# A change to a kernel

A Trainium2 kernel in raw Bass. Each change is traced through the code before it is run; then its result is given, and at the end why.

## The inputs

The reference program's inputs, by name, type and shape:

~~~text
L0_attn_hidden_states: float32 [8, 256, 256]
L0_attn_Wi: float32 [256, 256]
L0_attn_Wf: float32 [256, 256]
L0_attn_Wg: float32 [256, 256]
L0_attn_g_norm_weight: float32 [256]
L0_attn_Wo: float32 [256, 256]
L0_ffn_gate_w: float32 [8, 256]
L0_ffn_router_bias: float32 [8]
L0_ffn_W1: float32 [8, 256, 176]
L0_ffn_W3: float32 [8, 256, 176]
L0_ffn_W2: float32 [8, 176, 256]
L0_ffn_sw1: float32 [352, 256]
L0_ffn_sw3: float32 [352, 256]
L0_ffn_sw2: float32 [256, 352]
L1_attn_Wq: float32 [256, 256]
L1_attn_bq: float32 [256]
L1_attn_Wk: float32 [256, 256]
L1_attn_bk: float32 [256]
L1_attn_Wv: float32 [256, 256]
L1_attn_bv: float32 [256]
L1_attn_Wo: float32 [256, 256]
L1_attn_bo: float32 [256]
L1_ffn_gate_w: float32 [256, 16]
L1_ffn_expert_bias: float32 [16]
L1_ffn_shared_gate_w: float32 [256, 128]
L1_ffn_shared_up_w: float32 [256, 128]
L1_ffn_shared_down_w: float32 [128, 256]
L1_ffn_experts_gate_up: float32 [16, 256, 256]
L1_ffn_experts_down: float32 [16, 128, 256]
~~~

## The kernel

This version passes the check below. Parts that the changes do not touch are left out, as marked.

~~~python
import numpy as np
import concourse.bass as bass
from concourse import mybir
from contextlib import ExitStack
F32 = mybir.dt.float32
F16 = mybir.dt.float16
I32 = mybir.dt.int32
ALU = mybir.AluOpType
ACT = mybir.ActivationFunctionType
AX = mybir.AxisListType
P = 128
D = 256
KD = D // P
R = 8
B, S = 8, 256
BT = S // P
T = B * S
NTT = T // P
GT = 4
NG = NTT // GT
GW = GT * P
EPS = 1e-5
HEADS = 4
HD = D // HEADS
SCORE_SCALE = 0.5
BIG = 1.0e30
def turns(tiles, q):
    return len(range(q, tiles, R))
class Moe:
    def __init__(self, experts, hidden, shared):
        self.E, self.H, self.SH = experts, hidden, shared
        self.TILES = (2 * T + (P - 1) * experts) // P
        parts = -(-hidden // P)
        assert hidden % parts == 0
        self.KH = [hidden // parts] * parts
        self.KS = [min(P, shared - k) for k in range(0, shared, P)]
MOE0 = Moe(8, 176, 352)
MOE1 = Moe(16, 128, 128)
MAXE = 16
Q = 32
def macaron_kernel(nc, a, out):
    ctx = ExitStack()
    with ctx:
        def sb(name, shape, dt=F32):
            return ctx.enter_context(nc.sbuf_tensor(name, shape, dt))
        def sem(name):
            return ctx.enter_context(nc.semaphore(name))
        X = sb("X", [P, NTT, D])
        XT = sb("XT", [P, KD, T])
        XN = sb("XN", [P, NTT, D])
# ... lines 51 to 61 left out
        LAYERS = {}
# ... lines 63 to 89 left out
        ARENA = 14400
        arena = sb("arena", [P, ARENA])
        class Carve:
            def __init__(self):
                self.at = 0
# ... lines 95 to 170 left out
        xTb = c(2, KD, S)
# ... lines 172 to 175 left out
        bank = [ctx.enter_context(nc.psum_tensor(f"bank{i}", [P, 512], F32)) for i in range(8)]
        x_rows = nc.dram_tensor("slot_rows", (MOE1.TILES * P, D), F32, kind="Internal").ap()
        y_rows = {n: nc.dram_tensor(n + "_result_rows", (2 * T + L["m"].TILES * P, D), F32, kind="Internal").ap()
# ... lines 179 to 184 left out
        for n in ("f0", "h", "f1", "a"):
            if n in LAYERS:
                L = LAYERS[n]
# ... lines 188 to 202 left out
        def load_now(eng, name):
            for dst, src in dict(order)[name]:
                full = dst[tuple(slice(None) for _ in dst.shape)]
                eng.dma_start(full, src).then_inc(loads[name][0], 16)
        def loaded(eng, name):
            eng.wait_ge(*loads[name])
# ... lines 209 to 213 left out
            def __init__(self, of, start):
                self.sem, self.start = of, start
            def __call__(self, n):
                return self.sem, self.start + n
        made, left_at = {}, {}
        def count(name, total):
            if name not in made:
                made[name], left_at[name] = sem(name), 0
            got = Count(made[name], left_at[name])
            left_at[name] += total
            return got
        ROUTE_STEPS = 50
# ... lines 226 to 259 left out
        def known(j):
            return isinstance(j, int)
        def after(j, n):
            return not known(j) or j >= n
        def rounds(eng, tiles, body, more=0, ahead=None):
            ahead = ahead or (lambda j, n: None)
            turned = (tiles - 2 * R) // R
            rest = 2 * R - 2 + turned * R
            ahead(0, 2 * R - 2)
            for j in range(2 * R - 2):
                body(j, j % R, j // R)
            with eng.Fori(1, turned + 1) as i:
                ahead(R * i + R - 2, R)
                for u in range(R - 2, 2 * R - 2):
                    body(R * i + u, u % R, i + u // R)
            ahead(rest, tiles - rest)
            for j in range(rest, tiles + more):
                body(j, j % R, j // R)
        def sequences(eng, body):
            body(0, 0)
            body(1, 1)
            with eng.Fori(1, B // 2 - 1) as i:
                body(2 * i, 0)
                body(2 * i + 1, 1)
            body(B - 2, 0)
            body(B - 1, 1)
        def before(b, c):
            return (b, c - 1) if c else (b - 1, KD - 1)
        block = ctx.enter_context(nc.Block())
        @block.sync
        def _(sp):
            x_dram = a["x"].rearrange("(g t p) d -> g p t d", g=NG, p=P)
            def load_x(g):
                sp.dma_start(X[:, g * GT:(g + 1) * GT, :], x_dram[g]).then_inc(x_in[g], 16)
# ... lines 294 to 310 left out
            for n, s in enumerate(stages):
# ... lines 312 to 316 left out
                def load_rows(j, q, r):
                    if after(j, R):
                        sp.wait_ge(*s["r_xT_psum"](j - R + 1))
                    sp.dma_start(xs[q], x_rows[bass.ds(j * P, P), :]).then_inc(s["row_in"][q].sem, 16)
# ... lines 321 to 344 left out
            def scatter(dst, idx, src, done):
                pool.indirect_dma_start(out=dst, out_offset=bass.IndirectOffsetOnAxis(ap=idx, axis=0),
                                        in_=src, in_offset=None).then_inc(done.sem, 16)
            def copy_sequence(s, b):
                pool.wait_ge(*s["xT"](BT * (b + 1)))
                if b >= 2:
                    pool.wait_ge(*s["v_psum"](b - 1))
                pool.tensor_copy(xTb[:, b % 2], XT[:, :, b * S:(b + 1) * S]).then_inc(s["xTb"].sem, 1)
# ... lines 353 to 372 left out
        def _(act):
            act.wait_ge(eps_set, 1)
            def stdev(s, g):
                act.wait_ge(*s["aggr"](g + 1))
                act.activation(sd[:, bass.ds(g * GT, GT)], mv[:, bass.ds(g * GT, GT), 1], ACT.Sqrt,
                               bias=epsc[:, :]).then_inc(s["stdev"].sem, 1)
            def normalise(s, g):
                stdev(s, g)
                act.wait_ge(*s["shift"](g + 1))
                for i in range(GT * g, GT * (g + 1)):
                    act.activation(XN[:, i, :], X[:, i, :], ACT.Identity, scale=rs[:, i:i + 1],
                                   bias=shift[:, i:i + 1]).then_inc(s["xn"].sem, 1)
            def copy_xT(s, g, t, banks=2):
                act.wait_ge(*s["xT_psum"](GT * g + t + 1))
                act.activation(XT[:, :, bass.ds((GT * g + t) * P, P)],
                               bank[t % banks][:, 0:D].rearrange("p (k n) -> p k n", k=KD),
                               ACT.Copy).then_inc(s["xT"].sem, 1)
            def mixture(s):
                L = LAYERS[s["kind"]]
                m = L["m"]
                nk = len(m.KS)
                def logits(g):
                    act.wait_ge(*s["rl_psum"](g + 1))
                    act.activation(lgT, bank[6][:, 0:P], ACT.Copy).then_inc(s["rl_copied"].sem, 1)
                def shared_silu(first, end):
                    for n in range(first, end):
                        kp = m.KS[n % nk]
                        act.wait_ge(*s["up"](n + 1))
                        if n >= 2:
                            act.wait_ge(*s["hid"](n - 1))
                        act.activation(f_sg[n % 2][0:kp, :], bank[2 + n % 2][0:kp, :], ACT.Silu).then_inc(s["silu"].sem, 1)
# ... lines 404 to 412 left out
                def xT(j, q, r):
                    act.wait_ge(*s["r_xT_psum"](j + 1))
                    if after(j, 2):
                        act.wait_ge(*s["r_up"](j - 1))
                    act.activation(xsT[q % 2], bank[q % 2][:, 0:D].rearrange("p (k n) -> p k n", k=KD),
                                   ACT.Copy).then_inc(s["r_xT"].sem, 1)
                def silu(j, q, r):
                    act.wait_ge(*s["r_up"](j + 1))
                    if after(j, 2):
                        act.wait_ge(*s["r_hid"](j - 1))
                    act.activation(sg[q % 2][:, 0:m.H], bank[2 + q % 2][:, 0:m.H], ACT.Silu).then_inc(s["r_silu"].sem, 1)
                def y(j, q, r):
                    act.wait_ge(*s["r_down"](j + 1))
                    if after(j, R):
                        act.wait_ge(*s["y_out"][q](16 * r))
                    act.activation(ys[q], bank[6 + q % 2][:, 0:D], ACT.Copy).then_inc(s["r_y"].sem, 1)
                def step(j, q, r):
                    if not known(j) or j < m.TILES:
                        silu(j, q, r)
                    if not known(j) or j + 2 < m.TILES:
                        xT(j + 2, (q + 2) % R, None)
                    if after(j, 2):
                        y(j - 2, (q - 2) % R, r if q >= 2 else r - 1)
                xT(0, 0, 0)
# ... lines 437 to 461 left out
                def mean_squares(half):
                    act.wait_ge(*s["ms_psum"](2 * half + 2))
                    act.activation(g_ms[:, 2 * GT * half:2 * GT * (half + 1)], bank[1][:, 2 * GT * half:2 * GT * (half + 1)],
                                   ACT.Sqrt, scale=1.0 / D, bias=epsc[:, :]).then_inc(s["ms"].sem, 1)
                def second(g):
                    for c in range(KD):
                        n = KD * g + c
                        act.wait_ge(*s["scan"](n + 1))
                        if g:
                            act.wait_ge(*s["t"](n - KD + 1))
                        act.activation(g_so[c], g_o[c], ACT.Sigmoid).then_inc(s["so"].sem, 1)
# ... lines 473 to 485 left out
            def attention(s):
                def copy_group(g):
                    for t in range(GT):
                        copy_xT(s, g, t, banks=1)
                def queries(b, side):
                    act.wait_ge(*s["q_psum"](b + 1))
                    for c in range(KD):
                        act.activation(qT[:, side, c, :], bank[1][:, c * S:(c + 1) * S], ACT.Identity,
                                       bias=abq[:, c:c + 1]).then_inc(s["q"].sem, 1)
                def keys(b, side):
                    act.wait_ge(*s["k_psum"](b + 1))
                    for c in range(KD):
                        act.activation(kT[:, side, c, :], bank[1][:, c * S:(c + 1) * S], ACT.Identity,
                                       bias=abk[:, c:c + 1]).then_inc(s["k"].sem, 1)
                def exps(b, c):
                    for h in range(2):
                        n = HEADS * b + 2 * c + h
                        act.wait_ge(*s["nm"](n + 1))
                        if after(b, 1) or c:
                            act.wait_ge(*s["pT_psum"](n - 1))
                        for q in range(BT):
                            act.activation(pm[h][:, q, :], bank[2 + h][:, q * S:(q + 1) * S], ACT.Exp,
                                           scale=SCORE_SCALE, bias=nm[h][:, q:q + 1],
                                           accum_out=sm[h][:, q:q + 1]).then_inc(s["exp"].sem, 1)
                def copy_pT(b, c):
                    act.wait_ge(*s["pT_psum"](HEADS * b + 2 * c + 1))
                    if after(b, 1) or c:
                        act.wait_ge(*s["f_psum"](KD * b + c))
                    act.activation(pT[0], bank[4][:, :].rearrange("p (k n) -> p k n", k=2),
                                   ACT.Copy).then_inc(s["pT0"].sem, 1)
                def features(b, c, side):
                    act.wait_ge(*s["f_psum"](KD * b + c + 1))
                    act.activation(fT[:, side, c, :], bank[6][:, c * S:(c + 1) * S], ACT.Copy).then_inc(s["fT"].sem, 1)
                def step(b, side):
                    for c in range(KD):
                        pb, pc = before(b, c)
                        back = (after(b, 1) or c) and (not known(b) or pb < B)
                        if back:
                            copy_pT(pb, pc)
                        if known(b) and b < 2:
                            copy_xT(s, 2 + b, 2 * c, banks=1)
                        if not known(b) or b < B:
                            exps(b, c)
                        if c == 0 and (not known(b) or b + 1 < B):
                            queries(b + 1, 1 - side)
                        if c == 1 and (not known(b) or b + 1 < B):
                            keys(b + 1, 1 - side)
                        if back:
                            features(pb, pc, side if c else 1 - side)
                        if known(b) and b < 2:
                            copy_xT(s, 2 + b, 2 * c + 1, banks=1)
# ... lines 537 to 554 left out
        def _(pe):
            loaded(pe, "const")
            def transpose_x(s, g, t, banks=2):
                i = GT * g + t
                pe.wait_ge(*s["xn"](i + 1))
                if i >= banks:
                    pe.wait_ge(*s["xT"](i - banks + 1))
                for k in range(KD):
                    last = pe.transpose(bank[t % banks][:, k * P:(k + 1) * P], XN[:, i, k * P:(k + 1) * P], ident[:, :])
                last.then_inc(s["xT_psum"].sem, 1)
            def mixture(s):
                L = LAYERS[s["kind"]]
                m = L["m"]
                E, nk = m.E, len(m.KS)
                def logits_back(g):
                    pe.wait_ge(*s["rl_copied"](g + 1))
                    pe.transpose(bank[7][:, g * P:(g + 1) * P], lgT, ident[:, :]).then_inc(s["lg_psum"].sem, 1)
                def logits(g):
                    pe.wait_ge(*s["xT"](GT * (g + 1)))
                    for k in range(KD):
                        for t in range(GT):
                            last = pe.matmul(bank[6][t * Q:(t + 1) * Q, 0:P], L["router"][:, k, :],
                                             XT[:, k, (GT * g + t) * P:(GT * g + t + 1) * P],
                                             start=(k == 0), stop=(k == KD - 1))
                    last.then_inc(s["rl_psum"].sem, 1)
# ... lines 580 to 590 left out
                def shared_down(g):
                    pe.wait_ge(*s["hid"](nk * (g + 1)))
                    for t in range(GT):
                        i = GT * g + t
                        if i >= 2:
                            pe.wait_ge(*s["shared_added"](i - 1))
                        for c, kp in enumerate(m.KS):
                            last = pe.matmul(bank[6 + i % 2][:, 0:D], f_HT[g % 3][0:kp, c, t * P:(t + 1) * P],
                                             L["s2"][0:kp, c, :], start=(c == 0), stop=(c == nk - 1))
                        last.then_inc(s["down"].sem, 1)
# ... lines 601 to 611 left out
                def slot_tokens():
                    pe.wait_ge(*s["marks"](2))
                    for k in range(2):
                        for i in range(NTT):
                            last = pe.matmul(bank[1][:, k * m.TILES:(k + 1) * m.TILES], f_lo16[k][:, i, :],
                                             f_tok16[k][:, i, 0:m.TILES], start=(i == 0), stop=(i == NTT - 1))
                    last.then_inc(s["map_psum"].sem, 1)
# ... lines 619 to 636 left out
                def xT(j, q, r):
                    pe.wait_ge(*s["row_in"][q](16 * (r + 1)))
                    if after(j, 2):
                        pe.wait_ge(*s["r_xT"](j - 1))
                    for k in range(KD):
                        last = pe.transpose(bank[q % 2][:, k * P:(k + 1) * P], xs[q][:, k * P:(k + 1) * P], ident[:, :])
                    last.then_inc(s["r_xT_psum"].sem, 1)
                held = {}
                def experts(j, n):
                    back = 2 if after(j, 2) else 0
                    _, held["e"] = nc.values_load_multi_w_load_instructions(
                        f_eid[0:1, bass.ds(j - back, n + back)], engines=(mybir.EngineType.PE,), min_val=0, max_val=E - 1,
                        skip_runtime_bounds_check_because="the vector engine has limited them to the experts")
                    held["first"] = j if known(j) else R - 2
                    held["back"] = back
                def expert(j, q, ago):
                    at = j - held["first"] if known(j) else (q + ago - held["first"]) % R - ago
                    return held["e"][at + held["back"]]
                def up(j, q, r):
                    e = expert(j, q, 0)
                    pe.wait_ge(*s["r_xT"](j + 1))
                    if after(j, 2):
                        pe.wait_ge(*s["r_hid"](j - 1))
                    for k in range(KD):
                        last = pe.matmul(bank[2 + q % 2][:, 0:2 * m.H], xsT[q % 2][:, k, :],
                                         L["w13"][:, k, bass.ds(e, 1), :], start=(k == 0), stop=(k == KD - 1))
                    last.then_inc(s["r_up"].sem, 1)
                def hid(j, q, r):
                    pe.wait_ge(*s["r_hid"](j + 1))
                    if after(j, 2):
                        pe.wait_ge(*s["r_hT"](j - 1))
                    for k, kp in enumerate(m.KH):
                        last = pe.transpose(bank[4 + q % 2][0:kp, k * P:(k + 1) * P],
                                            hh[q % 2][:, k * kp:(k + 1) * kp], ident[:, :])
                    last.then_inc(s["r_hT_psum"].sem, 1)
                def down(j, q, r):
                    e = expert(j, q, 2)
                    pe.wait_ge(*s["r_hT"](j + 1))
                    if after(j, 2):
                        pe.wait_ge(*s["r_y"](j - 1))
                    for k, kp in enumerate(m.KH):
                        last = pe.matmul(bank[6 + q % 2][:, 0:D], hT[q % 2][0:kp, k, :],
                                         L["w2"][k][:, bass.ds(e, 1), :], start=(k == 0), stop=(k == len(m.KH) - 1))
                    last.then_inc(s["r_down"].sem, 1)
                def step(j, q, r):
                    if not known(j) or j < m.TILES:
                        up(j, q, r)
                    if not known(j) or j + 2 < m.TILES:
                        xT(j + 2, (q + 2) % R, r if q < R - 2 else r + 1)
                    if after(j, 1) and (not known(j) or j - 1 < m.TILES):
                        hid(j - 1, (q - 1) % R, None)
                    if after(j, 2):
                        down(j - 2, (q - 2) % R, None)
                loaded(pe, s["kind"] + "_experts")
# ... lines 691 to 696 left out
                def transpose_group(g):
                    for t in range(GT):
                        transpose_x(s, g, t, banks=1)
                def project(g):
                    pe.wait_ge(*s["xT"](GT * (g + 1)))
                    for c in range(KD):
                        n = KD * g + c
                        for k, (w, psum) in enumerate((("wf", s["f_psum"]), ("wi", s["i_psum"]), ("wg", s["g_psum"]))):
                            m = 3 * n + k
                            if m >= 4:
                                pe.wait_ge(*(s["in_"], s["t1"], s["gw"])[(m - 4) % 3]((m - 4) // 3 + 1))
                            for kk in range(KD):
                                last = pe.matmul(bank[2 + m % 4][:, :], hw[w][:, kk, c * P:(c + 1) * P],
                                                 XT[:, kk, g * GW:(g + 1) * GW], start=(kk == 0), stop=(kk == KD - 1))
                            last.then_inc(psum.sem, 1)
                            if g + 1 < NG and k < 2:
                                transpose_x(s, g + 1, 2 * c + k, banks=1)
                        if c == 0 and g:
                            squares(g - 1)
                def squares(g):
                    if g == 2:
                        pe.wait_ge(*s["ms"](1))
                    pe.wait_ge(*s["sq"](KD * (g + 1)))
                    for t in range(GT):
                        for c in range(KD):
                            last = pe.matmul(bank[1][:, GT * g + t:GT * g + t + 1], g_sq[:, g % 2, c, t * P:(t + 1) * P], ones[:, 0:1],
                                             start=(c == 0), stop=(c == KD - 1))
                    last.then_inc(s["ms_psum"].sem, 1)
                def project_out(g):
                    pe.wait_ge(*s["t"](KD * (g + 1)))
                    for t in range(GT):
                        i = GT * g + t
                        if i >= 2:
                            pe.wait_ge(*s["x_new"](i - 1))
                        for c in range(KD):
                            last = pe.matmul(bank[6 + t % 2][:, 0:D], g_t[:, g % 2, c, t * P:(t + 1) * P], hw["wo"][:, c, :],
                                             start=(c == 0), stop=(c == KD - 1))
                        last.then_inc(s["o_psum"].sem, 1)
                transpose_group(0)
                for g in range(NG):
                    project(g)
                    if g >= 2:
                        project_out(g - 2)
                squares(NG - 1)
                project_out(NG - 2)
                project_out(NG - 1)
            def attention(s):
                loaded(pe, "a")
                def transpose_group(g):
                    for t in range(GT):
                        transpose_x(s, g, t, banks=1)
                def project(b, w, psum):
                    for c in range(KD):
                        for k in range(KD):
                            last = pe.matmul(bank[1][:, c * S:(c + 1) * S], aw[w][:, k, c * P:(c + 1) * P],
                                             XT[:, k, bass.ds(b * S, S)], start=(k == 0), stop=(k == KD - 1))
                    last.then_inc(psum.sem, 1)
                def queries(b):
                    pe.wait_ge(*s["xT"](BT * (b + 1)))
                    if after(b, 1):
                        pe.wait_ge(*s["k"](KD * b))
                    project(b, "wq", s["q_psum"])
                def keys(b):
                    pe.wait_ge(*s["q"](KD * (b + 1)))
                    project(b, "wk", s["k_psum"])
                def values(b, side):
                    pe.wait_ge(*s["xTb"](b + 1))
                    if after(b, 3):
                        pe.wait_ge(*s["x_new"](BT * (b - 2)))
                    for t in range(BT):
                        for k in range(KD):
                            last = pe.matmul(bank[7][:, t * D:(t + 1) * D], xTb[:, side, k, t * P:(t + 1) * P],
                                             aw["wv"][:, k, :], start=(k == 0), stop=(k == KD - 1))
                    last.then_inc(s["v_psum"].sem, 1)
                def scores(b, c, side):
                    if c == 0:
                        pe.wait_ge(*s["k"](KD * (b + 1)))
                    if after(b, 1) or c:
                        pe.wait_ge(*s["exp"](BT * (HEADS * b + 2 * c)))
                    for q in range(BT):
                        for h in range(2):
                            r = slice(h * HD, (h + 1) * HD)
                            last = pe.matmul(bank[2 + h][:, q * S:(q + 1) * S], qT[r, side, c, q * P:(q + 1) * P],
                                             kT[r, side, c, :], start=True, stop=True)
                    last.then_inc(s["s_psum"].sem, 1)
                def transpose_weights(b, c):
                    for h in range(2):
                        n = HEADS * b + 2 * c + h
                        pe.wait_ge(*s["pm"](BT * (n + 1)))
                        if after(b, 1) or c:
                            pe.wait_ge(*s[f"pT{h}"](KD * b + c))
                        for k in range(BT):
                            for q in range(BT):
                                last = pe.transpose(bank[4 + h][:, k * S + q * P:k * S + (q + 1) * P],
                                                    pm[h][:, q, k * P:(k + 1) * P], ident[:, :])
                        last.then_inc(s["pT_psum"].sem, 1)
                def features(b, c, side):
                    pe.wait_ge(*s["pT0"](KD * b + c + 1))
                    pe.wait_ge(*s["pT1"](KD * b + c + 1))
                    if c == 0:
                        pe.wait_ge(*s["v"](b + 1))
                    if after(b, 1) or c:
                        pe.wait_ge(*s["fT"](KD * b + c))
                    for k in range(BT):
                        for h in range(2):
                            at = (2 * c + h) * HD
                            last = pe.matmul(bank[6][h * HD:(h + 1) * HD, c * S:(c + 1) * S], vv[:, side, k, at:at + HD],
                                             pT[h][:, k, :], start=(k == 0), stop=(k == BT - 1))
                    last.then_inc(s["f_psum"].sem, 1)
                def project_out(b, side):
                    pe.wait_ge(*s["fT"](KD * (b + 1)))
                    if not known(b) or b + 2 < B:
                        pe.wait_ge(*s["v"](b + 3))
                    else:
                        pe.wait_ge(*s["x_new"](BT * b))
                    for t in range(BT):
                        for c in range(KD):
                            last = pe.matmul(bank[7][:, t * D:(t + 1) * D], fT[:, side, c, t * P:(t + 1) * P],
                                             aw["wo"][:, c, :], start=(c == 0), stop=(c == KD - 1))
                    last.then_inc(s["o_psum"].sem, 1)
                def step(b, side):
                    for c in range(KD):
                        here = not known(b) or b < B
                        ahead = not known(b) or b + 1 < B
                        pb, pc = before(b, c)
                        back = (after(b, 1) or c) and (not known(b) or pb < B)
                        if here:
                            scores(b, c, side)
                        if back:
                            transpose_weights(pb, pc)
                        if known(b) and b < 2:
                            transpose_x(s, 2 + b, 2 * c, banks=1)
                        if ahead and c == 0:
                            queries(b + 1)
                            values(b + 1, 1 - side)
                        if ahead and c == 1:
                            keys(b + 1)
                        if c == 1 and after(b, 1):
                            project_out(b - 1, 1 - side)
                        if back:
                            features(pb, pc, side if c else 1 - side)
                        if known(b) and b < 2:
                            transpose_x(s, 2 + b, 2 * c + 1, banks=1)
                transpose_group(0)
                queries(0)
                keys(0)
                transpose_group(1)
                values(0, 0)
                sequences(pe, step)
                step(B, 0)
            for s in stages:
                if s["mixes"]:
                    mixture(s)
                elif s["kind"] == "h":
                    recurrence(s)
                else:
                    attention(s)
        @block.vector
        def _(dve):
            def x_tile(g, t):
                return X[:, bass.ds(GT * g + t, 1), :].rearrange("p a d -> p (a d)")
            def combine(s, g):
                dve.wait_ge(*s["y_in"][g](32))
                for i in range(GT * g, GT * (g + 1)):
                    dve.scalar_tensor_tensor(X[:, i, :], XN[:, i, :], wts[:, 0, i:i + 1], X[:, i, :],
                                             ALU.mult, ALU.add).then_inc(s["combined1"].sem, 1)
                for i in range(GT * g, GT * (g + 1)):
                    dve.wait_ge(*s["combined1"](i + 1))
                    dve.scalar_tensor_tensor(X[:, i, :], Y2[:, i, :], wts[:, 1, i:i + 1], X[:, i, :],
                                             ALU.mult, ALU.add).then_inc(s["x_new"].sem, 1)
            def moments(s, g):
                if s["prev"] is None:
                    dve.wait_ge(x_in[g], 16)
                else:
                    if s["prev"]["mixes"]:
                        combine(s["prev"], g)
                    dve.wait_ge(*s["prev"]["x_new"](GT * (g + 1)))
                for i in range(GT * g, GT * (g + 1)):
                    dve.bn_stats(st[:, i, :], X[:, i, :]).then_inc(s["stats"].sem, 1)
                for i in range(GT * g, GT * (g + 1)):
                    dve.wait_ge(*s["stats"](i + 1))
                    last = dve.bn_aggr(mv[:, i, :], st[:, i, :])
                last.then_inc(s["aggr"].sem, 1)
            def scales(s, g):
                span = slice(GT * g, GT * (g + 1))
                dve.wait_ge(*s["stdev"](g + 1))
                dve.reciprocal(rs[:, span], sd[:, span]).then_inc(s["rstd"].sem, 1)
                dve.wait_ge(*s["rstd"](g + 1))
                dve.scalar_tensor_tensor(shift[:, span], mv[:, span, 0], -1.0, rs[:, span],
                                         ALU.mult, ALU.mult).then_inc(s["shift"].sem, 1)
            def mixture(s):
                L = LAYERS[s["kind"]]
                m = L["m"]
                E, nk, NT = m.E, len(m.KS), m.TILES
                steps = [0]
                def chain(ins):
                    steps[0] += 1
                    ins.then_inc(s["route"].sem, 1)
                    dve.wait_ge(*s["route"](steps[0]))
                def by_expert(ap):
                    return ap[:, 0:NTT * E].rearrange("p (t e) -> p t e", e=E)
                score, sel, tmp, pos = (by_expert(x) for x in (f_score, f_sel, f_tmp, f_pos))
                oh = [by_expert(x) for x in f_oh]
                numbers = iota[:, 0:E]
                def over_experts(ap):
                    return ap.unsqueeze(2).broadcast_to((P, NTT, E))
                def choices():
                    dve.wait_ge(*s["scored"](1))
                    loaded(dve, s["kind"] + "_router")
                    chain(dve.tensor_tensor(sel, score, L["bias"][:, :].unsqueeze(1).broadcast_to((P, NTT, E)), ALU.add))
                    number = numbers.unsqueeze(1).broadcast_to((P, NTT, E))
                    for k in range(2):
                        top = f_top[:, k, :]
                        chain(dve.tensor_reduce(top, sel, AX.X, ALU.max))
                        chain(dve.tensor_tensor(tmp, sel, over_experts(top), ALU.is_equal))
                        chain(dve.scalar_tensor_tensor(tmp, number, float(E), tmp, ALU.subtract, ALU.mult))
                        chain(dve.tensor_reduce(f_sum, tmp, AX.X, ALU.min))
                        chain(dve.tensor_scalar(f_sum, f_sum, float(E), None, ALU.add))
                        chain(dve.tensor_tensor(oh[k], number, over_experts(f_sum), ALU.is_equal))
                        if k == 0:
                            chain(dve.scalar_tensor_tensor(sel, oh[0], -BIG, sel, ALU.mult, ALU.add))
                    chain(dve.memset(f_m16[:, NTT * E:(NTT + 1) * E], 0.0))
                    dve.tensor_tensor(f_m16[:, 0:NTT * E].rearrange("p (t e) -> p t e", e=E), oh[0], oh[1],
                                      ALU.add).then_inc(s["both"].sem, 1)
                def weights():
                    for k in range(2):
                        chain(dve.tensor_tensor(tmp, oh[k], score, ALU.mult))
                        chain(dve.tensor_reduce(f_top[:, k, :], tmp, AX.X, ALU.add))
                    chain(dve.tensor_tensor(f_sum, f_top[:, 0, :], f_top[:, 1, :], ALU.add))
                    if s["kind"] == "f0":
                        chain(dve.tensor_scalar(f_sum, f_sum, 1e-12, None, ALU.max))
                    else:
                        chain(dve.tensor_scalar(f_sum, f_sum, 1e-20, None, ALU.add))
                    chain(dve.reciprocal(f_sum, f_sum))
                    for k in range(2):
                        chain(dve.scalar_tensor_tensor(wts[:, k, :], f_top[:, k, :], 0.5, f_sum, ALU.mult, ALU.mult))
                def places():
                    dve.wait_ge(*s["pos_psum"](1))
                    p0 = bank[0][:, 0:NTT * E].rearrange("p (t e) -> p t e", e=E)
                    total = bank[0][:, NTT * E:(NTT + 1) * E]
                    tiles_i, tiles_f, cum, base = f_til[:, 0:E], f_tilf[:, 0:E], f_cum[:, 0:E], f_base[:, 0:E]
                    chain(dve.tensor_scalar(f_cnt[:, 0:E], total, float(P - 1), None, ALU.add))
                    chain(dve.tensor_scalar(tiles_i, f_cnt[:, 0:E], 7, None, ALU.arith_shift_right))
                    chain(dve.tensor_copy(tiles_f, tiles_i))
                    chain(dve.tensor_tensor_scan(cum, ones[:, 0:E], tiles_f, 0.0, ALU.mult, ALU.add))
                    chain(dve.tensor_tensor(base, cum, tiles_f, ALU.subtract))
                    chain(dve.tensor_scalar(base, base, float(P), None, ALU.mult))
                    chain(dve.tensor_tensor(pos, p0, base.unsqueeze(1).broadcast_to((P, NTT, E)), ALU.add))
                    for k in range(2):
                        chain(dve.tensor_tensor(tmp, oh[k], pos, ALU.mult))
                        chain(dve.tensor_reduce(f_slotf[:, k, :], tmp, AX.X, ALU.add))
                    flat = "p a b -> p (a b)"
                    si, sf = slots[:, :, :].rearrange(flat), f_slotf.rearrange(flat)
                    dve.tensor_copy(si, sf).then_inc(s["slotted"].sem, 1)
                def split_slots():
                    flat = "p a b -> p (a b)"
                    si = slots[:, :, :].rearrange(flat)
                    dve.wait_ge(*s["slotted"](1))
                    chain(dve.tensor_scalar(f_hi.rearrange(flat), si, 7, None, ALU.arith_shift_right))
                    chain(dve.tensor_scalar(f_lo.rearrange(flat), si, P - 1, None, ALU.bitwise_and))
                    chain(dve.tensor_copy(f_hif.rearrange(flat), f_hi.rearrange(flat)))
                    chain(dve.tensor_copy(f_lof.rearrange(flat), f_lo.rearrange(flat)))
                def mark(k):
                    chain(dve.tensor_tensor(f_hi16[k][:, :, 0:NT], iota[:, 0:NT].unsqueeze(1).broadcast_to((P, NTT, NT)),
                                            f_hif[:, k, :].unsqueeze(2).broadcast_to((P, NTT, NT)), ALU.is_equal))
                    chain(dve.tensor_tensor(f_tok16[k][:, :, 0:NT], f_hi16[k][:, :, 0:NT],
                                            tokens16[:, :].unsqueeze(2).broadcast_to((P, NTT, NT)), ALU.mult))
                    dve.tensor_tensor(f_lo16[k], iota[:, :].unsqueeze(1).broadcast_to((P, NTT, P)),
                                      f_lof[:, k, :].unsqueeze(2).broadcast_to((P, NTT, P)),
                                      ALU.is_equal).then_inc(s["marks"].sem, 1)
                def tile_experts():
                    ge = f_ge[:, 0:NT, 0:E]
                    chain(dve.tensor_tensor(ge, iota[0:1, 0:NT].unsqueeze(2).broadcast_to((1, NT, E)),
                                            f_cum[0:1, 0:E].unsqueeze(1).broadcast_to((1, NT, E)), ALU.is_ge))
                    chain(dve.tensor_reduce(f_eidf[:, 0:NT], ge, AX.X, ALU.add))
                    dve.tensor_scalar(f_eid[:, 0:NT], f_eidf[:, 0:NT], float(E - 1), None, ALU.min).then_inc(s["experts"].sem, 1)
                def rows():
                    dve.wait_ge(*s["map_psum"](1))
                    both = f_map[:, :, 0:NT]
                    full, empty, second = f_full[:, 0:NT], f_empty[:, 0:NT], f_second[:, 0:NT]
                    chain(dve.tensor_copy(both, bank[1][:, 0:2 * NT].rearrange("p (k j) -> p k j", k=2)))
                    chain(dve.tensor_tensor(full, both[:, 0, :], both[:, 1, :], ALU.add))
                    chain(dve.scalar_tensor_tensor(empty, full, 0.0, spare[:, 0:NT], ALU.is_equal, ALU.mult))
                    chain(dve.tensor_scalar(second, both[:, 1, :], 0.0, float(T), ALU.is_gt, ALU.mult))
                    chain(dve.scalar_tensor_tensor(full, full, -1.0, second, ALU.add, ALU.add))
                    dve.tensor_tensor(f_rows[:, 0:NT], full, empty, ALU.add).then_inc(s["rows"].sem, 1)
                def shared_hidden(first, end):
                    for n in range(first, end):
                        g, c = n // nk, n % nk
                        kp = m.KS[c]
                        dve.wait_ge(*s["silu"](n + 1))
                        if g >= 3:
                            dve.wait_ge(*s["down"](GT * (g - 2)))
                        dve.tensor_tensor(f_HT[g % 3][0:kp, c, :], f_sg[n % 2][0:kp, :], bank[4 + n % 2][0:kp, :],
                                          ALU.mult).then_inc(s["hid"].sem, 1)
                def shared_add(g):
                    for t in range(GT):
                        i = GT * g + t
                        dve.wait_ge(*s["down"](i + 1))
                        dve.scalar_tensor_tensor(X[:, i, :], bank[6 + i % 2][:, 0:D], 0.5, X[:, i, :],
                                                 ALU.mult, ALU.add).then_inc(s["shared_added"].sem, 1)
                moments(s, 0)
                moments(s, 1)
                for g in range(NG):
                    scales(s, g)
                    if g + 2 < NG:
                        moments(s, g + 2)
                choices()
                shared_hidden(0, 1)
                places()
                split_slots()
                shared_hidden(1, 3)
                for k in range(2):
                    mark(k)
                    if nk > 1:
                        shared_hidden(3 + k, 4 + k)
                tile_experts()
                if nk > 1:
                    shared_hidden(5, 3 * nk)
                shared_add(0)
                shared_hidden(3 * nk, 4 * nk)
                rows()
                weights()
                for g in range(1, NG):
                    shared_add(g)
                dve.wait_ge(*s["shared_added"](NTT))
                assert steps[0] == ROUTE_STEPS, steps
                def hid(j, q, r):
                    dve.wait_ge(*s["r_silu"](j + 1))
                    if after(j, 2):
                        dve.wait_ge(*s["r_hT_psum"](j - 1))
                    dve.tensor_tensor(hh[q % 2][:, 0:m.H], sg[q % 2][:, 0:m.H], bank[2 + q % 2][:, m.H:2 * m.H],
                                      ALU.mult).then_inc(s["r_hid"].sem, 1)
                def hidT(j, q, r):
                    dve.wait_ge(*s["r_hT_psum"](j + 1))
                    if after(j, 2):
                        dve.wait_ge(*s["r_down"](j - 1))
                    for k, kp in enumerate(m.KH):
                        last = dve.tensor_copy(hT[q % 2][0:kp, k, :], bank[4 + q % 2][0:kp, k * P:(k + 1) * P])
                    last.then_inc(s["r_hT"].sem, 1)
                def step(j, q, r):
                    if after(j, 1):
                        hidT(j - 1, (q - 1) % R, None)
                    if not known(j) or j < NT:
                        hid(j, q, r)
                rounds(dve, NT, step, more=1)
            def recurrence(s):
                def front(g):
                    for c in range(KD):
                        n = KD * g + c
                        dve.wait_ge(*s["si"](n + 1))
                        dve.tensor_tensor(g_t1[c], g_si[c], bank[2 + (3 * n + 1) % 4][:, :], ALU.mult).then_inc(s["t1"].sem, 1)
                        dve.wait_ge(*s["t1"](n + 1))
                        dve.tensor_tensor(g_t1[c], g_t1[c], g_in[c], ALU.mult).then_inc(s["t2"].sem, 1)
                        dve.wait_ge(*s["t2"](n + 1))
                        for b in range(GW // S):
                            seq = slice(b * S, (b + 1) * S)
                            last = dve.tensor_tensor_scan(g_o[c][:, seq], g_keep[c][:, seq], g_t1[c][:, seq], 0.0,
                                                          ALU.mult, ALU.add)
                        last.then_inc(s["scan"].sem, 1)
                def back(g):
                    for c in range(KD):
                        n = KD * g + c
                        dve.wait_ge(*s["so"](n + 1))
                        dve.tensor_tensor(g_so[c], g_o[c], g_so[c], ALU.mult).then_inc(s["t3"].sem, 1)
                        dve.wait_ge(*s["t3"](n + 1))
                        dve.wait_ge(*s["gw"](n + 1))
                        if g >= 2:
                            dve.wait_ge(*s["o_psum"](GT * (g - 1)))
                        dve.tensor_tensor(g_t[:, g % 2, c, :], g_so[c], g_gw[c], ALU.mult).then_inc(s["t"].sem, 1)
                def output_scales(half):
                    span = slice(2 * GT * half, 2 * GT * (half + 1))
                    dve.wait_ge(*s["ms"](half + 1))
                    dve.reciprocal(g_rms[:, span], g_ms[:, span]).then_inc(s["rms"].sem, 1)
                    dve.wait_ge(*s["rms"](half + 1))
                def add_out(s, g):
                    for i in range(GT * g, GT * (g + 1)):
                        dve.wait_ge(*s["o_psum"](i + 1))
                        dve.scalar_tensor_tensor(X[:, i, :], bank[6 + i % 2][:, 0:D], g_rms[:, i:i + 1], X[:, i, :],
                                                 ALU.mult, ALU.add).then_inc(s["x_new"].sem, 1)
                for g in range(2):
                    moments(s, g)
                    scales(s, g)
                for g in range(NG):
                    front(g)
                    if g + 2 < NG:
                        moments(s, g + 2)
                        scales(s, g + 2)
                    if g == 2:
                        output_scales(0)
                    if g >= 2:
                        add_out(s, g - 2)
                    back(g)
                output_scales(1)
                add_out(s, NG - 2)
                add_out(s, NG - 1)
            def attention(s):
                loaded(dve, "a")
                def rest(s, g):
                    scales(s, g)
                    span = slice(GT * g, GT * (g + 1))
                    dve.wait_ge(*s["xn"](GT * (g + 1)))
                    dve.tensor_tensor(X[:, span, :], X[:, span, :], abo[:, :].unsqueeze(1).broadcast_to((P, GT, D)),
                                      ALU.add).then_inc(s["bo"].sem, 1)
                def values(b, side):
                    dve.wait_ge(*s["v_psum"](b + 1))
                    if after(b, 2):
                        dve.wait_ge(*s["f_psum"](KD * (b - 1)))
                    dve.tensor_tensor(vv[:, side], bank[7][:, :].rearrange("p (t d) -> p t d", t=BT),
                                      abv[:, :].unsqueeze(1).broadcast_to((P, BT, D)), ALU.add).then_inc(s["v"].sem, 1)
                def maxima(b, c):
                    dve.wait_ge(*s["s_psum"](KD * b + c + 1))
                    for h in range(2):
                        n = HEADS * b + 2 * c + h
                        dve.tensor_reduce(mx[h], bank[2 + h][:, :].rearrange("p (q n) -> p q n", q=BT),
                                          AX.X, ALU.max).then_inc(s["mx"].sem, 1)
                        dve.wait_ge(*s["mx"](n + 1))
                        dve.tensor_scalar(nm[h], mx[h], -SCORE_SCALE, None, ALU.mult).then_inc(s["nm"].sem, 1)
                def copy_pT(b, c):
                    dve.wait_ge(*s["pT_psum"](HEADS * b + 2 * c + 2))
                    if after(b, 1) or c:
                        dve.wait_ge(*s["f_psum"](KD * b + c))
                    dve.tensor_copy(pT[1], bank[5][:, :].rearrange("p (k n) -> p k n", k=2)).then_inc(s["pT1"].sem, 1)
                def weights(b, c):
                    for h in range(2):
                        n = HEADS * b + 2 * c + h
                        dve.wait_ge(*s["exp"](BT * (n + 1)))
                        dve.reciprocal(ri[h], sm[h]).then_inc(s["ri"].sem, 1)
                        dve.wait_ge(*s["ri"](n + 1))
                        for q in range(BT):
                            dve.tensor_scalar(pm[h][:, q, :], pm[h][:, q, :], ri[h][:, q:q + 1], None,
                                              ALU.mult).then_inc(s["pm"].sem, 1)
                def add_out(b):
                    dve.wait_ge(*s["o_psum"](b + 1))
                    dve.wait_ge(*s["bo"](NG))
                    for t in range(BT):
                        x = X[:, bass.ds(BT * b + t, 1), :].rearrange("p a d -> p (a d)")
                        dve.tensor_tensor(x, bank[7][:, t * D:(t + 1) * D], x, ALU.add).then_inc(s["x_new"].sem, 1)
                def step(b, side):
                    for c in range(KD):
                        if not known(b) or b < B:
                            maxima(b, c)
                        if c == 0 and after(b, 2):
                            add_out(b - 2)
                        if c == 1 and (not known(b) or b + 1 < B):
                            values(b + 1, 1 - side)
                        pb, pc = before(b, c)
                        if (after(b, 1) or c) and (not known(b) or pb < B):
                            copy_pT(pb, pc)
                        if not known(b) or b < B:
                            weights(b, c)
                    if known(b) and b == B:
                        add_out(b - 1)
                moments(s, 0)
                moments(s, 1)
                rest(s, 0)
                rest(s, 1)
                moments(s, 2)
                values(0, 0)
                rest(s, 2)
                moments(s, 3)
                rest(s, 3)
                sequences(dve, step)
                step(B, 0)
            for s in stages:
                if s["mixes"]:
                    mixture(s)
                elif s["kind"] == "h":
                    recurrence(s)
                else:
                    attention(s)
            for g in range(NG):
                combine(stages[-1], g)
def constants():
    k = np.arange(P)
    return {
        "ident": np.eye(P, dtype=np.float32),
        "ones": np.ones((P, P), np.float32),
        "ones16": np.ones((P, P), np.float16),
        "before16": (k[:, None] < k[None, :]).astype(np.float16),
        "iota": np.broadcast_to(k.astype(np.float32), (P, P)).copy(),
        "tokens16": (1 + k[:, None] + P * np.arange(NTT)[None, :]).astype(np.float16),
        "spare": (2 * T + 1 + k[:, None] + P * np.arange(MOE1.TILES)[None, :]).astype(np.float32),
    }
def kernel(**inputs):
    import concourse.bacc as _bacc
    from concourse.bass_utils import run_bass_kernel_spmd as _run
    v = {k: np.asarray(x) for k, x in inputs.items()}
    def on_partitions(w):
        return np.ascontiguousarray(np.moveaxis(w.reshape(-1, P, *w.shape[1:]), 0, 1))
    def rows(w):
        n = -(-w.shape[0] // P)
        full = np.zeros((n * P, w.shape[1]), w.dtype)
        full[:w.shape[0]] = w
        return on_partitions(full)
    arrays = dict(constants())
    arrays["x"] = np.ascontiguousarray(v["L0_attn_hidden_states"].reshape(T, D))
    f0, f1, h, at = "L0_ffn_", "L1_ffn_", "L0_attn_", "L1_attn_"
    arrays["f0_router"] = on_partitions(v[f0 + "gate_w"].T)
    arrays["f0_bias"] = np.broadcast_to(v[f0 + "router_bias"], (P, MOE0.E)).copy()
    arrays["f0_w13"] = on_partitions(np.concatenate([v[f0 + "W1"], v[f0 + "W3"]], axis=2).transpose(1, 0, 2))
    arrays["f0_w2"] = np.ascontiguousarray(v[f0 + "W2"].transpose(1, 0, 2))
    arrays["f0_s1"] = on_partitions(v[f0 + "sw1"].T)
    arrays["f0_s3"] = on_partitions(v[f0 + "sw3"].T)
    arrays["f0_s2"] = rows(v[f0 + "sw2"].T)
    arrays["f1_router"] = on_partitions(v[f1 + "gate_w"])
    arrays["f1_bias"] = np.broadcast_to(v[f1 + "expert_bias"], (P, MOE1.E)).copy()
    arrays["f1_w13"] = on_partitions(v[f1 + "experts_gate_up"].transpose(1, 0, 2))
    arrays["f1_w2"] = np.ascontiguousarray(v[f1 + "experts_down"].transpose(1, 0, 2))
    arrays["f1_s1"] = on_partitions(v[f1 + "shared_gate_w"])
    arrays["f1_s3"] = on_partitions(v[f1 + "shared_up_w"])
    arrays["f1_s2"] = rows(v[f1 + "shared_down_w"])
    for n, src in (("wf", "Wf"), ("wi", "Wi"), ("wg", "Wg"), ("wo", "Wo")):
        arrays["h_" + n] = on_partitions(v[h + src].T)
    arrays["h_norm"] = np.ascontiguousarray(v[h + "g_norm_weight"].reshape(KD, P).T)
    for n in ("q", "k", "v", "o"):
        arrays["a_w" + n] = on_partitions(v[at + "W" + n])
    arrays["a_bq"] = np.ascontiguousarray(v[at + "bq"].reshape(KD, P).T)
    arrays["a_bk"] = np.ascontiguousarray(v[at + "bk"].reshape(KD, P).T)
    arrays["a_bv"] = np.broadcast_to(v[at + "bv"], (P, D)).copy()
    arrays["a_bo"] = np.broadcast_to(v[at + "bo"], (P, D)).copy()
    nc = _bacc.Bacc("TRN2", target_bir_lowering=False, num_devices=1)
    args = {n: nc.dram_tensor("in_" + n, x.shape, mybir.dt.from_np(x.dtype), kind="ExternalInput").ap()
            for n, x in arrays.items()}
    out = nc.dram_tensor("out_x", (T, D), F32, kind="ExternalOutput").ap()
# ... lines 1222 to 1225 left out
~~~

## The check

Each version is built for the chip and then run in the instruction-level simulator with its race detector on. The run must end, and the outputs must be finite and agree with the reference within bounds. A version can fail by a data race, a semaphore race, a deadlock, NaN or inf, wrong values, a read of memory that it has not written, or a refusal by the build. The simulator fills memory that was never written with NaN and refuses most reads of bytes that still belong to an earlier tile.

## Change 1, to the kernel above

~~~diff
--- before.py
+++ after.py
@@ -864,13 +864,14 @@
                     dve.wait_ge(*s["combined1"](i + 1))
                     dve.scalar_tensor_tensor(X[:, i, :], Y2[:, i, :], wts[:, 1, i:i + 1], X[:, i, :],
                                              ALU.mult, ALU.add).then_inc(s["x_new"].sem, 1)
-            def moments(s, g):
+            def taken(s, g):
                 if s["prev"] is None:
                     dve.wait_ge(x_in[g], 16)
                 else:
                     if s["prev"]["mixes"]:
                         combine(s["prev"], g)
                     dve.wait_ge(*s["prev"]["x_new"](GT * (g + 1)))
+            def moments(s, g):
                 for i in range(GT * g, GT * (g + 1)):
                     dve.bn_stats(st[:, i, :], X[:, i, :]).then_inc(s["stats"].sem, 1)
                 for i in range(GT * g, GT * (g + 1)):
@@ -995,12 +996,14 @@
                         dve.wait_ge(*s["down"](i + 1))
                         dve.scalar_tensor_tensor(X[:, i, :], bank[6 + i % 2][:, 0:D], 0.5, X[:, i, :],
                                                  ALU.mult, ALU.add).then_inc(s["shared_added"].sem, 1)
+                taken(s, 0)
                 moments(s, 0)
-                moments(s, 1)
                 for g in range(NG):
+                    if g + 1 < NG:
+                        taken(s, g + 1)
                     scales(s, g)
-                    if g + 2 < NG:
-                        moments(s, g + 2)
+                    if g + 1 < NG:
+                        moments(s, g + 1)
                 choices()
                 shared_hidden(0, 1)
                 places()
@@ -1075,11 +1078,13 @@
                         dve.scalar_tensor_tensor(X[:, i, :], bank[6 + i % 2][:, 0:D], g_rms[:, i:i + 1], X[:, i, :],
                                                  ALU.mult, ALU.add).then_inc(s["x_new"].sem, 1)
                 for g in range(2):
+                    taken(s, g)
                     moments(s, g)
                     scales(s, g)
                 for g in range(NG):
                     front(g)
                     if g + 2 < NG:
+                        taken(s, g + 2)
                         moments(s, g + 2)
                         scales(s, g + 2)
                     if g == 2:
@@ -1093,7 +1098,6 @@
             def attention(s):
                 loaded(dve, "a")
                 def rest(s, g):
-                    scales(s, g)
                     span = slice(GT * g, GT * (g + 1))
                     dve.wait_ge(*s["xn"](GT * (g + 1)))
                     dve.tensor_tensor(X[:, span, :], X[:, span, :], abo[:, :].unsqueeze(1).broadcast_to((P, GT, D)),
@@ -1147,15 +1151,17 @@
                             weights(b, c)
                     if known(b) and b == B:
                         add_out(b - 1)
+                taken(s, 0)
                 moments(s, 0)
-                moments(s, 1)
-                rest(s, 0)
-                rest(s, 1)
-                moments(s, 2)
-                values(0, 0)
-                rest(s, 2)
-                moments(s, 3)
-                rest(s, 3)
+                for g in range(NG):
+                    if g + 1 < NG:
+                        taken(s, g + 1)
+                    scales(s, g)
+                    if g + 1 < NG:
+                        moments(s, g + 1)
+                    if g == 2:
+                        values(0, 0)
+                    rest(s, g)
                 sequences(dve, step)
                 step(B, 0)
             for s in stages:
~~~

### Trace

1. The hunks, in order.
   - `moments` is split. The x_in, combine and x_new waits move to a new `taken(s, g)`; `moments` keeps bn_stats and bn_aggr (X, st, mv; semaphores stats, aggr).
   - The mixture's opening is reordered: `taken(g + 1)`, `scales(g)`, `moments(g + 1)`.
   - The recurrence gets `taken` directly before each `moments`.
   - `rest` in attention loses its `scales` call.
   - Attention's opening becomes a loop of `taken(g + 1)`, `scales(g)`, `moments(g + 1)`, `values(0, 0)` at g = 2, `rest(g)`.
   - No buffer, bank, shape or semaphore is new.

2. Coverage of the split. Does any call of `moments` now lack its entry wait? The vector block is printed whole. The mixture takes 0 before the loop, then 1, 2, 3 at g = 0, 1, 2. The recurrence takes 0, 1 in its first loop and 2, 3 in its second. Attention takes the same four as the mixture. Each group is taken once per stage, so x_new and combined1 still grow by 4 per group, and 16 increments per stage remain. `combine` is defined above `taken`, and `taken` is in the scope of all three stage functions.

3. Data from `taken` to `moments`. With `prev["mixes"]`, combine waits `y_in[g](32)`, makes X in two passes with a wait on `combined1(i + 1)` between them, and increments x_new. `taken` then does `dve.wait_ge(*s["prev"]["x_new"](GT * (g + 1)))`: 4, 8, 12, 16. The wait stands on the same engine ahead of the later bn_stats, now with `scales` between them. `scales` writes only rs and shift, so X stays as it was when the wait passed. For the first stage, x_in[g] at 16 plays the same part, a full DMA count as the Trainium skill requires on its DMA page.

4. XN hazard. Combine reads XN[:, i, :], which ACT's `normalise` later overwrites. Can ACT write group g + 1 before combine has read it? ACT needs `aggr(g + 2)` for group g + 1; that follows taken(g + 1) on DVE, including the x_new wait. The second combine pass follows waits on combined1, so the XN readers are finished. At g = 0, `scales(0)` releases ACT only for tiles 0 to 3, while taken(1) concerned tiles 4 to 7. These are disjoint.

5. Mixture order, run by hand. DVE: taken0, moments0 (aggr = 1), taken1, scales0 (waits stdev 1), moments1 (aggr = 2), taken2, scales1 (stdev 2), moments2, taken3, scales2, moments3 (aggr = 4), scales3. Formerly aggr reached 2 before scales0. Does ACT need that lead? `stdev(s, g)` waits exactly `aggr(g + 1)`, and `normalise` calls stdev, then waits `shift(g + 1)`. For g = 0: aggr 1, stdev 1, shift 1. For g = 1: aggr 2 arrives after scales0, with nothing from ACT's group 1 needed before it. At g = 3, aggr 4 precedes scales3. Each link goes from an earlier DVE item to ACT and back to a later DVE item; no cycle arises in the printed functions. The ACT driver lines 404 to 412 and 437 on are left out, so their interleaving is not claimed.

6. Operands of `scales`. It reads sd, mv and rs. Waiting on stdev(g + 1) implies ACT saw aggr(g + 1), incremented by the last bn_aggr of the group. The Trainium skill calls the VectorE queue strict FIFO on its PSUM page, and warns on the VectorE page that a same-engine read after write needs a semaphore. Here the stdev wait covers mv by way of ACT, and `rstd` covers rs. Between bn_stats and bn_aggr the stats wait is unchanged. mv is indexed by tile, so moments1 writing tiles 4 to 7 cannot touch span 0 to 3 while ACT reads it.

7. Recurrence. taken then moments then scales is textually the old sequence, for g = 0, 1 and g + 2. This closes.

8. Attention, first trips. taken0, moments0, taken1, scales0, moments1, then rest(0), which waits `xn(4)`. Those four increments need stdev 1 and shift 1, both served by scales0. ACT reading X for normalise and DVE adding abo to the same span: the xn wait orders them. rest(0) touches tiles 0 to 3 only; moments1 read tiles 4 to 7. Trip g = 1: taken2, scales1, moments2, rest(1) on xn(8), served by shift 2. So removing `scales` from `rest` leaves each rest preceded by its own scales in the loop.

9. Attention, g = 2, the most delicate point. taken3, scales2 (waits stdev 3), moments3, values(0, 0), rest(2). Formerly values(0, 0) came before scales2. Could ACT need values(0, 0) before it issues stdev 3? DVE's `values` increments only `v`. Printed waiters on v are PE `features` (c == 0) and PE `project_out`; both are first called from `step`, after transpose_group(0), queries(0), keys(0), transpose_group(1) and values(0, 0). The printed ACT waits in copy_xT, queries and keys are on xT_psum, q_psum and k_psum, fed by those PE preliminaries, which need xn up to 8 and xT. Both come from groups 0 and 1, already scaled. ACT's exps need nm from `maxima`, which DVE issues only after rest(3), in both versions. Hence no printed ACT action ahead of normalise(2) depends on v.

10. The opposite edge: does values(0, 0) need something later on DVE? It waits `v_psum(1)`. PE values(0, 0) waits xTb(1) from Pool, which waits xT(2); for b = 0 there is no v wait. PE first finishes transpose_group(1), needing xn 8 and ACT's copies. If ACT sits in normalise(2) waiting shift 3, scales2 has already supplied it, which is easier than before. rest(2), waiting xn(12), needs shift 3, present. rest(3) needs aggr 4 (moments3 at g = 2) and shift 4 (scales3 at g = 3).

11. taken3 and taken2 in attention now run ahead of some rests. Their only outside input is y_in[2] and y_in[3]. The DMAs that raise them belong to the previous mixture; the lines that issue them are left out. Attention's printed Pool work ahead of DVE's steps, copy_sequence, waits on xT and v_psum, not on bo, and rest raises only bo. The printed waiter on bo is `add_out`, at bo(4) = bo(NG), within the steps.

12. Weighing. No data race shows: X and XN are closed by x_new, aggr and xn. No semaphore gains a second producer or a different total. The riskiest changed access is bn_stats on X in `moments(g + 1)` after `scales(g)`, closed by the `x_new` wait at the end of `taken`; the riskiest order is scales2 ahead of values(0, 0), closed by v having no printed ACT waiter and no PE waiter before the steps. What remains is the unseen ACT and Pool driver order. The forecast is a pass.

Verdict before the run: it passes the check (chance of passing: 91 in 100).

### Result

The version failed with a data race.

~~~text
PsumBankConflict: PSUM bank conflict (core 0): DVE READ(bank7) and the earlier PE WRITE(bank7) both use PSUM bank 7, partitions 0-31, and nothing orders them: the earlier instruction is PE instruction #1664 and engine DVE is only synchronized with PE instructions through #1653.
Prior Instruction I-8730 :  PE Matmult wait:S[xTb]>=2 out=[dt.float32@bank7_set:[[512, 128], [1, 256]]] in=[dt.float32@a_wv_set:[[512, 128], [1, 256]], dt.float32@arena_set+6656:[[14400, 128], [1, 128]]] start_tensor_calc=True stop_tensor_calc=False tile_size=(128, 128) tile_position=(0, 0) 
Current Instruction I-12316 : DVE TensorTensor wait:S[v_psum]>=1 out=[dt.float32@arena_set+2048:[[14400, 128], [1, 512]]] in=[dt.float32@bank7_set:[[512, 128], [1, 512]], dt.float32@a_bv_set:[[256, 128], [0, 2], [1, 256]]] op=AluOpType.add  update:S[v]++1
~~~

## Trying a fix

DVE's `values(0, 0)` (wait `v_psum` >= 1) reads bank 7. Nothing orders it with the first matmul of PE's `values(1, 1)` (wait `xTb` >= 2), which overwrites the bank. PE's `values` waits on `x_new` only from b = 3, and on `v` never. The old guard was indirect: in `step(0)`, PE first runs `transpose_x(s, 2, 0)`, which waits xn(9). ACT's `normalise(2)` raises that after shift(3) from `scales(s, 2)`, and `rest(s, 2)` ran that after `values(0, 0)`. The change puts `scales(s, g)` ahead of `values(0, 0)` at g == 2, so xn(9) no longer implies the read. A repair must put the read before shift(3) again. A new PE wait on `v` could also do; moving the call also keeps the old order of values and scales 2.

~~~diff
--- before.py
+++ after.py
@@ -1160,7 +1160,7 @@
                     if g + 1 < NG:
                         moments(s, g + 1)
-                    if g == 2:
+                    rest(s, g)
+                    if g == 1:
                         values(0, 0)
-                    rest(s, g)
                 sequences(dve, step)
                 step(B, 0)
~~~

After `rest(s, 1)`, DVE reads bank 7 before `scales(s, 2)`, so shift(3), xn(9) and PE's next write follow it. The counts are unchanged. The new risk is a deadlock if v_psum(1) needed later DVE work, but aggr(3), shift(2) and xn(8) are already served, as in the passing kernel, where `values(0, 0)` also came before group 3 was taken. The left-out ACT driver order is the same, so a hidden second fault is unlikely. Chance of passing: 93 in 100.

The patched version passed the check.

The pass confirms that the bank 7 read must be ordered before PE's next write; the patched version was not run on a chip. The patch cures the fault, giving up only the places of `taken(s, 3)`, `scales(s, 2)` and `moments(s, 3)` ahead of `values(0, 0)`. "A repair must put the read before shift(3) again" is too strong: the PE wait on `v` that the next sentence of the try names could serve without that. The guard stays indirect.

## Why change 1 failed

The rule comes from the code plus the Trainium skill's PSUM page, which has PSUM guarded by bank and quadrant: a PE overwrite of bank 7 must follow the DVE read of its previous contents. Before change 1 program order on DVE supplied this, through ACT's normalising and PE's transpose.

A chip could be harmed too (not run): sequence 0's values may be overwritten, and the PSUM page says a PE write and a VectorE read in one bank and quadrant at the same time raise `PSUM_COLLISION`, with wrong data.

The trace in hindsight. Step 9 stopped short, though what it says about deadlock holds. It asked only "Could ACT need values(0, 0) before it issues stdev 3?", and listed those who wait on `v`. It did not ask which PE writer of bank 7 fails to wait on `v`. Listing those writers would have shown PE `values(1, 1)` with only `xTb(2)`, `after(b, 3)` being false; `copy_sequence` for b = 1 needs only `xT(4)`. Asking what then held that write back would have led to the moved `scales`.

Step 12 is false in turn: "No data race shows: X and XN are closed" weighs no PSUM bank, and its claim that the order is closed because `v` has no early waiter takes the defect for the proof. Step 10 checked what `values(0, 0)`, `rest(2)` and `rest(3)` wait for, not what must wait for the read. Steps 2 to 8 hold for the X, XN and statistics hazards they test, but for one slip in step 8: `scales0` does not serve stdev 1. ACT raises `stdev` after `aggr(1)` from `moments(s, 0)`; `scales(s, 0)` waits for it and raises only `rstd` and `shift`.

To carry over. When a read of a PSUM bank is moved later past instructions that signal other engines, or such instructions are moved ahead of it, list the bank's next writers and check that each still waits, directly or through a chain, for the read itself or for something that the reading engine completes after it; absence of early waiters on the read's own semaphore is a warning, not a closure.
